# A change to a kernel

A Trainium2 kernel in raw Bass. Each change is traced through the code before it is run; then its result is given, and at the end why.

## The inputs

The reference program's inputs, by name, type and shape:

~~~text
L0_attn_hidden_states: float32 [4, 1024, 128]
L0_attn_w_q: float32 [1024, 128]
L0_attn_w_k: float32 [256, 128]
L0_attn_w_v: float32 [256, 128]
L0_attn_w_o: float32 [128, 1024]
L0_attn_w_kgen: float32 [3, 128]
L0_attn_b_kgen: float32 [3]
L0_attn_w_conv: float32 [128, 1, 3]
L0_attn_b_conv: float32 [128]
L0_ffn_Wr: float32 [128, 8]
L0_ffn_br: float32 [8]
L0_ffn_W1: float32 [8, 128, 512]
L0_ffn_b1: float32 [8, 512]
L0_ffn_W2: float32 [8, 512, 128]
L0_ffn_b2: float32 [8, 128]
L1_attn_Wqkv: float32 [1536, 128]
L1_attn_Wo: float32 [128, 512]
L1_ffn_router_w: float32 [128, 16]
L1_ffn_router_b: float32 [16]
L1_ffn_w1: float32 [16, 128, 256]
L1_ffn_b1: float32 [16, 256]
L1_ffn_w2: float32 [16, 256, 128]
L1_ffn_b2: float32 [16, 128]
~~~

## The kernel

This version passes the check below. Parts that the changes do not touch are left out, as marked.

~~~python
from contextlib import ExitStack
import numpy as np
import concourse.bass as bass
from concourse import mybir
F32, BF16, F16, U32 = (mybir.dt.float32, mybir.dt.bfloat16, mybir.dt.float16, mybir.dt.uint32)
ALU = mybir.AluOpType
ACT = mybir.ActivationFunctionType
AX = mybir.AxisListType.X
P = 128
BANK = 512
START = 1
EPS = 1e-5
def gated_layers(nc, x_in, w_q, w_k, w_v, w_o, w_kgen, b_kgen, w_conv, b_conv,
                 wr0, br0, w1_0, b1_0, w2_0, b2_0, w_qkv, w_o1, wr1, br1, w1_1, b1_1, w2_1, b2_1,
                 pos_t, out):
    B, S, C = x_in.shape
    D = 64
    NH = w_q.shape[0] // D
    NKV = w_k.shape[0] // D
    REP = NH // NKV
# ... lines 21 to 33 left out
    col, n = {}, 0
    for name, w in names:
        col[name] = n
        n += w.shape[0] * w.shape[1] // C
    WCOLS = n
    ctx = ExitStack()
    with ctx:
# ... lines 41 to 44 left out
        ps = ctx.enter_context(nc.psum_tensor("ps", [P, 8, BANK], F32))
# ... lines 46 to 48 left out
        big2 = sb("big2", [P, T, NH * D])
        wt = sb("wt", [P, WCOLS])
# ... lines 51 to 53 left out
        kst = sb("kst", [P, NKV, S], F16)
        kst2 = sb("kst2", [P, NKV, S], F16)
        vbd = sb("vbd", [P, NKV, T, OC])
        qhi = [sb(f"qhi{i}", [P, S], F16) for i in range(2)]
        q2 = [sb(f"q2{i}", [P, S], F16) for i in range(2)]
        wq_dup = [sb(f"wq_dup{i}", [P, P]) for i in range(2)]
        wk_dup = sb("wk_dup", [P, NKV, P])
# ... lines 61 to 97 left out
        acc = spare[:, 3 * S:3 * S + BANK].rearrange("p (t c) -> p t c", c=C)
        top8 = wk_dup[:].rearrange("p k c -> p (k c)")[:, 0:NT * 8].rearrange("p (t e) -> p t e", e=8)
        def named(*names):
            return [sem(name) for name in names]
        x_loaded = [sem(f"x_loaded{b}") for b in range(B)]
        expert_loaded = [sem(f"expert_loaded{b}") for b in range(B)]
        qkv_loaded, weights_loaded, small_loaded, stored = named("qkv_loaded", "weights_loaded", "small_loaded", "stored")
        ident_ready, pool_step, consts_ready, spread_ready, zeros_ready, chunks_ready = named(
            "ident_ready", "pool_step", "consts_ready", "spread_ready", "zeros_ready", "chunks_ready")
        w_psum, w_copied = named("w_psum", "w_copied")
        dve_step, centered, squared, var_ready, std_ready, normed, xt_psum, xt_copied = named(
            "dve_step", "centered", "squared", "var_ready", "std_ready", "normed", "xt_psum", "xt_copied")
        ctx_ready, dyn_psum, sig_ready, gate_psum, route_psum, route_ready = named(
            "ctx_ready", "dyn_psum", "sig_ready", "gate_psum", "route_psum", "route_ready")
# ... lines 112 to 119 stand in the diff
            "st_psum", "e_ready", "sum_step", "sum_ready", "z_psum", "zinv_ready", "zb_psum", "p_ready")
        pv_psum, o_ready, y_psum, prod_ready, x_ready = named(
            "pv_psum", "o_ready", "y_psum", "prod_ready", "x_ready")
        logits_psum, shifted, r_exp, share_ready, st_psum1, e_ready1 = named(
            "logits_psum", "shifted", "r_exp", "share_ready", "st_psum1", "e_ready1")
        ct_psum, ct_ready, b2_psum, b2_ready, b2_cleared, b2_loaded = named(
            "ct_psum", "ct_ready", "b2_psum", "b2_ready", "b2_cleared", "b2_loaded")
        experts1_loaded = [sem(f"experts1_loaded{g}") for g in range(4)]
        x_hi_ready, x_lo_ready, w_hi_ready, w_lo_ready, mid_hi_ready, mid_lo_ready = named(
            "x_hi_ready", "x_lo_ready", "w_hi_ready", "w_lo_ready", "mid_hi_ready", "mid_lo_ready")
        up_psum, up_ready, down_psum, acc_ready, gate1_ready, pos_loaded, ones_ready, masks_ready = named(
            "up_psum", "up_ready", "down_psum", "acc_ready", "gate1_ready", "pos_loaded", "ones_ready",
            "masks_ready")
        selectors_ready, v1_psum, v1_ready, qk_psum, qkf_ready, qk_hi, qk_ready = named(
# ... lines 134 to 139 left out
        flat2 = big2[:].rearrange("p a b -> p (a b)")
        up_w = flat1[:, 0:E1 * F1].rearrange("p (e f) -> p e f", e=E1)
        down_w = flat1[:, E1 * F1:2 * E1 * F1].rearrange("p (e f c) -> p e f c", e=E1, f=F1 // P)
        gate1 = flat2[:, 0:NT * C].rearrange("p (t c) -> p t c", c=C)
        FN = F1 // P * BANK
        mid1 = flat2[:, NT * C:NT * C + 2 * FN].rearrange("p (a f t) -> p a f t", a=2, f=F1 // P)
        mid_hi, mid_lo = [flat2[:, NT * C + (2 + i) * FN:NT * C + (3 + i) * FN].bitcast(F16)
                          .rearrange("p (a f t) -> p a f t", a=2, f=F1 // P) for i in range(2)]
        halves = vbd[:].rearrange("p k t c -> p (k t c)").bitcast(F16)
        up_hi = halves[:, 0:E1 * F1].rearrange("p (e f) -> p e f", e=E1)
        down_hi = halves[:, E1 * F1:2 * E1 * F1].rearrange("p (e f c) -> p e f c", e=E1, f=F1 // P)
        x_hi = kst[:].rearrange("p b s -> p (b s)")
        x_lo = kst2[:].rearrange("p b s -> p (b s)")
        GROUPS = 4
        PER = E1 // GROUPS
        small = flat1[:, 0:E1 * F1].bitcast(F16)
        whole_chunks = row_chunks[:].rearrange("p j q -> p (j q)").bitcast(F16)
        ORDER = {(0, 0): 0, (1, 0): 1, (0, 1): 2, (1, 1): 3, (0, 2): 4, (0, 3): 5, (1, 2): 6, (1, 3): 7}
        b2_blocks = [w[:, 0:4, :].rearrange("p a c -> p (a c)") for w in att_t]
        share_t = [wt[:, (T + 4 + b) * P:(T + 5 + b) * P] for b in range(B)]
# ... lines 160 to 174 left out
        words = ([wt[:, i * BANK:(i + 1) * BANK] for i in range(3)] + [hcur_odd[:, i * BANK:(i + 1) * BANK] for i in range(2)]
# ... lines 176 to 183 left out
        att1 = ([flat2[:, NT * C + i * S:NT * C + (i + 1) * S] for i in range(4)]
# ... lines 185 to 187 left out
        unused = wt[:, 0:2 * S].bitcast(F16)
        qhis = [qhi[0][:], qhi[1][:], unused[:, 0:S], unused[:, S:2 * S]]
        q2s = [q2[0][:], q2[1][:], unused[:, 2 * S:3 * S], unused[:, 3 * S:4 * S]]
        zinv1 = wk_dup[:].rearrange("p k c -> p (k c)")
        ones_half = wq_dup[0][:, 0:D]
        sums1 = [[att_t[half][:].rearrange("p f c -> p (f c)")[:, m * BANK:(m + 1) * BANK] for m in range(2)] for half in range(2)]
        xn = flat1[:, 0:NT * C].rearrange("p (t c) -> p t c", c=C)
        turned_x = [xnt[:, b, 1:S + 1].rearrange("p (t c) -> p t c", c=C) for b in range(B)]
        def normed_x(L, b):
            return xn[:, b * T:(b + 1) * T, :] if L == 0 else turned_x[b]
        sq = vbd[:].rearrange("p k t c -> p (k t c)")[:, 0:NT * C].rearrange("p (t c) -> p t c", c=C)
        last_sq = pos2.rearrange("p (t c) -> p t c", c=C)
        def squares(L, b):
            return last_sq if L and b == B - 1 else sq[:, b * T:(b + 1) * T, :]
        wraw = big2[:].rearrange("p a b -> p (a b)")[:, 0:WCOLS]
        fourth_region = flat2[:, 0:T * BANK].rearrange("p (u q) -> p u q", q=BANK)
        V = flat2[:, T * BANK:T * BANK + NKV * T * D].rearrange("p (g u d) -> p g u d", g=NKV, d=D)
        outs = flat2[:, 12 * BANK:14 * BANK].rearrange("p (a q) -> p a q", a=2)
        far_keys = flat2[:, 14 * BANK:16 * BANK].bitcast(F16).rearrange("p (g k) -> p g k", g=NKV)
        q_whole = flat2[:, 14 * BANK:16 * BANK].rearrange("p (a q) -> p a q", a=2)
        hmids = [spare[:, i * F0 // P * BANK:(i + 1) * F0 // P * BANK].rearrange("p (f t) -> p f t", f=F0 // P) for i in range(2)]
        gates_t = [flat1[:, i * BANK:(i + 1) * BANK] for i in range(2)]
        experts = flat1[:, NT * C:NT * C + 2 * B * F0].rearrange("p (w b f) -> p w b f", w=2, b=B)
        w1e = experts[:, 0]
        w2e = experts[:, 1].rearrange("p b (n c) -> p b n c", c=C)
        g_all = vbd[:].rearrange("p k t c -> p (k t c)")[:, 0:NT * C].rearrange("p (t c) -> p t c", c=C)
        hcurs = [hcur, hcur_odd]
        hperm = pos2
        sums = [w[:].rearrange("p f c -> p (f c)")[:, 0:BANK] for w in att_t]
        SLOTS = B * NH * 2
        U = S // P
        MROWS = slice(D, D + 32)
        turned = ps[:, 7, 0:P]
        z_ps = ps[:, 7, P:2 * P]
        s_ps = ps[:, 0:2, :].rearrange("p a b -> p (a b)")
        early_ps = ps[:, 6:8, :].rearrange("p a b -> p (a b)")
        W1B = S // BANK
        def wide(ap, n):
            shape = list(ap.shape) + [n]
            return ap.unsqueeze(len(ap.shape)).to_broadcast(shape)
        def head_of(h):
            pair = h // 2 % (NH // 2)
            return h // (4 * NH // 2), 2 * pair + h % 2, pair // (REP // 2), h // NH % 2
        def weights_of(h):
# ... lines 232 to 240 stand in the diff
        DOWN_AT = {(-10, 0): (0, 0), (-10, 1): (0, 1), (-9, 0): (1, 0), (-9, 1): (1, 1), (-7, 1): (2, 0), (-7, 2): (2, 1),
                   (-6, 2): (3, 0), (-6, 3): (3, 1), (-4, 0): (4, 0), (-4, 1): (4, 1), (-3, 1): (5, 0), (-3, 2): (5, 1),
                   (-2, 2): (6, 0), (-2, 3): (6, 1), (-1, 1): (7, 0), (-1, 2): (7, 1)}
        TURN_AT = {(-9, 2): 0, (-7, 0): 1, (-5, 2): 2, (-3, 0): 3, (-3, 3): 4, (-1, 0): 5, (-1, 1): 6, (-1, 3): 7}
        def shared_of(h):
            if h % (2 * NH) not in SHARED:
                return None
# ... lines 248 to 253 stand in the diff
            return h // 2 - 2 if 0 <= h // 2 - 2 < SLOTS // 2 else None
        def x_bank(L, u):
            return 6 + u % 2 if L and u // W1B == B - 1 else u % 2
        def chain(signal, ins, eng, tally):
            tally[0] += 1
            ins.then_inc(signal, 1)
            eng.wait_ge(signal, tally[0])
        def place_of(s):
            half, blk = (0, s) if s < HALF else (1, s - HALF)
            return half, blk, max(0, blk - half * HALF) * P
        def sum_count(k, s, m):
            return k * 22 + 2 * (s if s < HALF else s - 1) + m + 1
        block = ctx.enter_context(nc.Block())
        @block.sync
        def _(sp):
# ... lines 269 to 271 left out
            def load_weight(name, w, signal):
                dst = wraw[:, col[name]:col[name] + w.shape[0] * w.shape[1] // C]
# ... lines 274 to 307 left out
            sp.wait_ge(pv_psum, (SLOTS // 2 - 1) * U)
            for g in range(GROUPS):
                some = slice(g * PER, (g + 1) * PER)
# ... lines 311 to 326 left out
        def _(pool):
            step = [0]
            chain(pool_step, nc.gpsimd.memset(ident[:], 0.0), pool, step)
            nc.gpsimd.affine_select(out=ident[:], in_=ident[:], compare_op=ALU.not_equal, fill=1.0, base=0,
                                    pattern=[[-1, P]], channel_multiplier=1).then_inc(ident_ready, 1)
            nc.gpsimd.memset(xnt[:, :, 0:1], 0.0)
            nc.gpsimd.memset(xnt[:, :, S + 1:S + 2], 0.0)
            nc.gpsimd.memset(third[:], 1.0 / 3.0).then_inc(consts_ready, 1)
            chain(pool_step, nc.gpsimd.memset(carry[:], 1.0), pool, step)
            nc.gpsimd.memset(carry[:, :, 0:1], 0.0).then_inc(masks_ready, 1)
            nc.gpsimd.memset(kst2[:], 0.0)
            nc.gpsimd.memset(q2[0][:], 0.0)
            nc.gpsimd.memset(q2[1][:], 0.0).then_inc(zeros_ready, 1)
            chain(pool_step, nc.gpsimd.memset(mask_qk[:], 0.0), pool, step)
            chain(pool_step, nc.gpsimd.memset(mask_kq[:], 0.0), pool, step)
            nc.gpsimd.affine_select(out=mask_qk[:], in_=mask_qk[:], compare_op=ALU.is_ge, fill=MASKED, base=0,
# ... lines 343 to 358 stand in the diff
                i, cols = q_place(h)
                pool.wait_ge(q_hi, h + 1)
                if h >= 4:
                    pool.wait_ge(st_psum, (h - 3) * U)
                nc.gpsimd.tensor_tensor(q2[i][0:D, cols], q_whole[0:D, h % 2], qhi[i][0:D, cols],
                                        ALU.subtract).then_inc(q_ready, 1)
            def sum_units(h, u):
                e, w = weights_of(h), sums[h % 2]
                if u == 1 and h >= 2:
                    pool.wait_ge(z_psum, h - 1)
                pool.wait_ge(e_ready, h * U + u + 1)
                if u > 1:
                    pool.wait_ge(sum_step, h * (U - 2) + u - 1)
                last = nc.gpsimd.tensor_tensor(w, e[:, 0] if u == 1 else w, e[:, u], ALU.add)
                last.then_inc(sum_step if u < U - 1 else sum_ready, 1)
            permute(0)
            for h in range(-4, SLOTS):
# ... lines 376 to 385 left out
                if h % (2 * NH) == NH + 2 and h // (2 * NH) + 1 < B and h > 0:
                    permute(h // (2 * NH) + 1)
            def smaller_x(b):
                pool.wait_ge(x_hi_ready, b + 1)
                nc.gpsimd.tensor_tensor(x_lo[:, b * S:(b + 1) * S], xnt[:, b, 1:S + 1], x_hi[:, b * S:(b + 1) * S],
                                        ALU.subtract).then_inc(x_lo_ready, 1)
            def smaller_weights(which, g):
                n, some = ORDER[which, g], slice(g * PER, (g + 1) * PER)
                whole, leading = ((up_w, up_hi), (down_w.rearrange("p e f c -> p e (f c)"),
# ... lines 395 to 400 left out
                nc.gpsimd.tensor_tensor(lesser_group(which, g).rearrange("p (e f) -> p e f", e=PER), whole[:, some, :],
                                        leading[:, some, :], ALU.subtract).then_inc(w_lo_ready, 1)
# ... lines 403 to 427 left out
            nc.gpsimd.memset(kst2[0:D, 0:2, :], 0.0).then_inc(ones_ready, 1)
            pool.wait_ge(up_psum, T * E1 * 2)
            nc.gpsimd.memset(kst2[0:D, 2:4, :], 0.0).then_inc(ones_ready, 1)
# ... lines 431 to 469 left out
        def _(act):
# ... lines 471 to 477 left out
            def copy_x(L, b):
                for u in range(b * W1B, (b + 1) * W1B):
                    act.wait_ge(xt_psum, L * B * W1B + u + 1)
                    nc.scalar.copy(xnt[:, b, bass.ds(1 + u % W1B * BANK, BANK)],
                                   ps[:, x_bank(L, u), :]).then_inc(xt_copied, 1)
            def copy_weights(u):
                act.wait_ge(w_psum, u + 1)
                nc.scalar.copy(wt[:, u * BANK:(u + 1) * BANK], ps[:, 2 if u % 2 == 0 else 6, :]).then_inc(w_copied, 1)
            def sigmoids(i):
                some = slice(0, 2) if i == 0 else slice(2, B)
# ... lines 488 to 491 left out
            def hidden(i, part):
                b = i // W1B
# ... lines 494 to 501 left out
            def gate_half(i):
# ... lines 503 to 505 left out
                nc.scalar.activation(gates_t[i % 2], ps[:, 6, :], ACT.Silu, bias=b2e[:, i // W1B:i // W1B + 1]).then_inc(gt_ready, 1)
# ... lines 507 to 535 left out
            def whole_queries(k):
                act.wait_ge(q_psum, k + 1)
                if k:
                    act.wait_ge(q_ready, 2 * k)
                    act.wait_ge(q_hi, 2 * k)
                nc.scalar.mul(q_whole[0:D, 0], ps[0:D, 7, :], SCALE)
                nc.scalar.mul(q_whole[0:D, 1], ps[D:P, 7, :], SCALE).then_inc(q_copied, 1)
            def q_leading(h):
                i, cols = q_place(h)
                act.wait_ge(q_copied, h // 2 + 1)
                if h >= 4:
                    act.wait_ge(q_ready, h - 3)
                    act.wait_ge(st_psum, (h - 3) * U)
                nc.scalar.copy(qhi[i][0:D, cols], q_whole[0:D, h % 2])
                nc.scalar.copy(qhi[i][D:P, cols], q_whole[0:D, h % 2]).then_inc(q_hi, 1)
            def max_rows(h):
                i, cols = q_place(h)
                act.wait_ge(mt_psum, h + 1)
                if h >= 4:
                    act.wait_ge(st_psum, (h - 3) * U)
                for t in range(HALF):
                    c0 = cols.start + t * P
                    last = nc.scalar.mul(q2[i][MROWS, c0:c0 + P], turned[32 * t:32 * t + 32, :], 0.5)
                last.then_inc(mt_ready, 1)
            def exps(h, u):
                act.wait_ge(st_psum, h * U + u + 1)
                if h >= 4:
                    act.wait_ge(pv_psum, (h // 2 - 2) * U + u + 1)
                nc.scalar.activation(weights_of(h)[:, u, :], ps[:, 2 + u % 2, :], ACT.Exp).then_inc(e_ready, 1)
            def copy_shared(h):
# ... lines 566 to 583 stand in the diff
                    act.wait_ge(y_psum, k - 1)
                nc.scalar.mul(outs[:, k % 2], ps[:, 4, :], 1.0 / (NCH + 1e-9)).then_inc(o_ready, 1)
            def leading_x(b):
                act.wait_ge(xt_copied, B * W1B + (b + 1) * W1B)
                nc.scalar.copy(x_hi[:, b * S:(b + 1) * S], xnt[:, b, 1:S + 1]).then_inc(x_hi_ready, 1)
            def leading_weights(which, g):
                some = slice(g * PER, (g + 1) * PER)
                act.wait_ge(experts1_loaded[g], 16 * 3)
                if which and g == GROUPS - 2:
                    act.wait_ge(x_ready, 2 * B)
                whole, half = ((up_w, up_hi), (down_w, down_hi))[which]
                nc.scalar.copy(half[:, some], whole[:, some]).then_inc(w_hi_ready, 1)
            def routing_exp(i):
                some = slice(0, NT - T) if i == 0 else slice(NT - T, NT)
                act.wait_ge(shifted, i + 1)
                nc.scalar.activation(rt[1][:, some, :], rt[0][:, some, :], ACT.Exp).then_inc(r_exp, 1)
            def copy_shares(b):
# ... lines 601 to 603 left out
                nc.scalar.copy(share_t[b], turned).then_inc(ct_ready, 1)
            def bias_of(u):
                act.wait_ge(b2_psum, u + 1)
                nc.scalar.copy(gate1[:, 4 * u:4 * u + 4, :].rearrange("p a b -> p (a b)"), ps[:, 6, :]).then_inc(b2_ready, 1)
            def middle(n):
                e = n % E1
                for f in range(F1 // P):
# ... lines 611 to 613 left out
                    if n == 0 and f == 0:
                        act.wait_ge(pv_psum, SLOTS // 2 * U)
# ... lines 616 to 622 left out
                nc.scalar.copy(mid_hi[:, e % 2], mid1[:, e % 2]).then_inc(mid_hi_ready, 1)
            def copy_values1(n):
# ... lines 625 to 628 left out
                nc.scalar.copy(v1[b % 2][:, t, :], ps[:, 6 if b else 7, :]).then_inc(v1_ready, 1)
            def leading(k, m, half):
                j, cols = k % 2 * 2 + m, slice(half * BANK, (half + 1) * BANK)
# ... lines 632 to 635 left out
                nc.scalar.copy(kst[D:P, j, cols], qkf[m][D:P, cols])
                nc.scalar.copy(kst2[D:P, j, cols], qkf[m][D:P, cols])
                nc.scalar.mul(qhis[j][0:D, cols], qkf[m][0:D, cols], SCALE)
                nc.scalar.mul(qhis[j][D:P, cols], qkf[m][0:D, cols], SCALE).then_inc(qk_hi, 1)
# ... lines 640 to 682 left out
            for h in range(-11, SLOTS + 4):
# ... lines 684 to 692 left out
                if h > 2 * NH and h % (2 * NH) == 7:
                    square(1, h // (2 * NH) - 1)
# ... lines 695 to 789 left out
        def _(dve):
# ... lines 791 to 793 left out
            def mean(L, b):
                tiles = slice(b * T, (b + 1) * T)
# ... lines 796 to 801 left out
            def centre(L, b):
                tiles = slice(b * T, (b + 1) * T)
                nc.vector.tensor_tensor(normed_x(L, b), x_sb[:, tiles, :], wide(stat[:, 1, tiles], C),
                                        ALU.subtract).then_inc(centered, 1)
            def variance(L, b):
                tiles = slice(b * T, (b + 1) * T)
# ... lines 808 to 811 left out
            def rescale(L, b):
                tiles = slice(b * T, (b + 1) * T)
# ... lines 814 to 818 left out
            def context(b):
                dve.wait_ge(xt_copied, W1B * (b + 1))
# ... lines 821 to 829 left out
            def gate_taps(i):
                some = slice(0, 2) if i == 0 else slice(2, B)
# ... lines 832 to 837 left out
            def convolve(b, k):
                wg, hc = lambda k: conv_wg[:, b, k:k + 1], hcurs[b % 2]
                if k == 0:
                    if b >= 2:
                        dve.wait_ge(perm_ready, b - 1)
                        dve.wait_ge(q_psum, (b - 1) * NH)
                    nc.vector.tensor_scalar(hc[:], xnt[:, b, 1:S + 1], wg(1), wg(3), ALU.mult,
                                            ALU.add).then_inc(conv_step, 1)
                else:
                    dve.wait_ge(conv_step, b * 2 + k)
                    first = 0 if k == 1 else 2
                    nc.vector.scalar_tensor_tensor(out=hc[:], in0=xnt[:, b, first:first + S], scalar=wg(first),
                                                   in1=hc[:], op0=ALU.mult,
                                                   op1=ALU.add).then_inc(conv_step if k == 1 else conv_ready, 1)
            def keys_rest(h):
                what, b, g, i = shared_of(h)
# ... lines 854 to 862 stand in the diff
                    dve.wait_ge(mt_psum, h - 1)
                nc.vector.tensor_reduce(negm[h % 2][:, t, 0:16], s_ps.rearrange("p (u c r) -> p c u r", u=U, c=NCH),
                                        mybir.AxisListType.XY, ALU.max, negate=True).then_inc(s_max, 1)
            def invert(h):
                dve.wait_ge(z_psum, h + 1)
                if h:
                    dve.wait_ge(zb_psum, h)
                nc.vector.reciprocal(zinv[:], z_ps).then_inc(zinv_ready, 1)
            def normalize(h, i):
                e = weights_of(h)[:, 2 * i:2 * i + 2, :]
                dve.wait_ge(zb_psum, h + 1)
                nc.vector.tensor_tensor(e, e, ps[:, 5, :].unsqueeze(1).to_broadcast([P, 2, BANK]),
                                        ALU.mult).then_inc(p_ready, 1)
            def add_gated(n):
                tiles = slice(n * HALF, (n + 1) * HALF)
                dve.wait_ge(y_psum, (n + 1) * NH // 2)
                dve.wait_ge(g_ready, n + 1)
                nc.vector.tensor_tensor(g_all[:, tiles, :], ps[:, 6, :].rearrange("p (t c) -> p t c", c=C),
                                        g_all[:, tiles, :], ALU.mult).then_inc(prod_ready, 1)
                dve.wait_ge(prod_ready, n + 1)
                nc.vector.tensor_tensor(x_sb[:, tiles, :], x_sb[:, tiles, :], g_all[:, tiles, :], ALU.add).then_inc(x_ready, 1)
            def shift_logits(i):
                some = slice(0, NT - T) if i == 0 else slice(NT - T, NT)
                n = some.stop - some.start
# ... lines 887 to 894 stand in the diff
                do(nc.vector.tensor_tensor(rt[0][:, some, :], logits, rb, ALU.add))
                do(nc.vector.tensor_reduce(row, rt[0][:, some, :], AX, ALU.max))
                nc.vector.tensor_tensor(rt[0][:, some, :], rt[0][:, some, :], wide(row, E1), ALU.subtract).then_inc(shifted, 1)
            def share_out(b):
                some = slice(b * T, (b + 1) * T)
                n = some.stop - some.start
                part = [w[:, some, :] for w in rt]
                total, inverse, above = stat[:, 1, some], stat[:, 2, some], stat[:, 3, some]
                dve.wait_ge(r_exp, b // (B - 1) + 1)
                do(nc.vector.tensor_reduce(total, part[1], AX, ALU.add))
                do(nc.vector.reciprocal(inverse, total))
                do(nc.vector.tensor_tensor(part[2], part[1], wide(inverse, E1), ALU.mult))
                for t in range(some.start, some.stop):
# ... lines 908 to 924 left out
            def gate_tiles(i):
                dve.wait_ge(gx_psum, i + 1)
                dve.wait_ge(var_ready, i // W1B + 1)
# ... lines 928 to 968 left out
            for h in range(-11, SLOTS + 6):
# ... lines 970 to 977 left out
                if h == -6:
                    do(nc.vector.tensor_copy(ident_h[:], ident[:]))
                    dve.wait_ge(zeros_ready, 1)
                    for kv in range(NKV):
                        last = nc.vector.tensor_copy(kst2[MROWS, kv, :].rearrange("p (u c r) -> p u c r", u=U, c=NCH),
                                                     wide(row_chunk[MROWS, :].unsqueeze(1).to_broadcast([32, U, NCH]), P // NCH))
# ... lines 984 to 1012 left out
                if h % 2 and pair_left(h) is not None and pair_left(h) % (NH // 2) == NH // 2 - 1:
                    add_gated(pair_left(h) // (NH // 2))
                if 0 < h < SLOTS - 2 * NH and h % (2 * NH) in range(NH - 3, NH):
                    convolve(h // (2 * NH) + 1, h % (2 * NH) - NH + 3)
                if 2 * NH < h < SLOTS:
                    if h % (2 * NH) == 4:
                        mean(1, h // (2 * NH) - 1)
                    if h % (2 * NH) == 6:
                        centre(1, h // (2 * NH) - 1)
                    if h % (2 * NH) == 8:
                        variance(1, h // (2 * NH) - 1)
# ... lines 1024 to 1026 left out
            def split_middle(n):
                dve.wait_ge(mid_hi_ready, n + 1)
                nc.vector.tensor_tensor(mid_lo[:, n % 2], mid1[:, n % 2], mid_hi[:, n % 2],
                                        ALU.subtract).then_inc(mid_lo_ready, 1)
            def add_expert(n):
                k, e = n // E1, n % E1
                dve.wait_ge(down_psum, n + 1)
                dve.wait_ge(share_ready, k // W1B + 1)
                if e == 0 and k:
                    dve.wait_ge(b2_ready, k + 1)
                for t in range(4):
                    i = n * 4 + t
                    whole, part = gate1[:, k * 4 + t, :], ps[:, 4 + e % 2, t * C:(t + 1) * C]
# ... lines 1040 to 1044 left out
                    else:
                        nc.vector.scalar_tensor_tensor(
                            out=whole if e == E1 - 1 else acc[:, t, :], in0=part, scalar=weight,
                            in1=whole if e == 0 else acc[:, t, :], op0=ALU.mult, op1=ALU.add).then_inc(acc_ready, 1)
# ... lines 1049 to 1052 left out
            def add_positions(k, m, half):
                cols = slice(half * BANK, (half + 1) * BANK)
# ... lines 1055 to 1059 left out
                nc.vector.tensor_tensor(qkf[m][:, cols], ps[:, 7, :], pos2[:, cols], ALU.add).then_inc(qkf_ready, 1)
            def rest(k, m, half):
                j, cols = k % 2 * 2 + m, slice(half * BANK, (half + 1) * BANK)
                dve.wait_ge(qk_hi, 4 * k + 2 * m + half + 1)
                nc.vector.tensor_tensor(kst[0:D, j, cols], qkf[m][D:P, cols], kst[D:P, j, cols], ALU.subtract)
                nc.vector.scalar_tensor_tensor(out=q2s[j][D:P, cols], in0=qkf[m][0:D, cols], scalar=SCALE,
                                               in1=qhis[j][0:D, cols], op0=ALU.mult, op1=ALU.subtract).then_inc(qk_ready, 1)
# ... lines 1067 to 1077 left out
            def selectors(j):
                dve.wait_ge(ones_ready, j // 2 + 1)
                nc.vector.tensor_scalar(kst2[0:32, j, :], ident[0:32, 16 * (j % 2):16 * (j % 2) + 1].to_broadcast([32, S]),
# ... lines 1081 to 1122 left out
            def add_gated1(b, half):
                n = 2 * b + half
                tiles = slice(n * HALF, (n + 1) * HALF)
# ... lines 1126 to 1176 left out
        def _(pe):
            def turn_x(L, b):
                for u in range(b * W1B, (b + 1) * W1B):
# ... lines 1180 to 1183 left out
                    elif L or u >= 2:
                        pe.wait_ge(xt_copied, L * B * W1B + u - 1)
                    for i in range(4):
                        last = nc.tensor.transpose(ps[:, x_bank(L, u), i * P:(i + 1) * P], normed_x(L, b)[:, u % W1B * 4 + i, :],
                                                   ident[:])
                    last.then_inc(xt_psum, 1)
            def turn_weights(u):
                if u >= 2:
                    pe.wait_ge(w_copied, u - 1)
# ... lines 1193 to 1213 left out
            def hidden(i, part):
                b, half = i // W1B, i % W1B
# ... lines 1216 to 1224 left out
            def gate_half(i, part):
# ... lines 1226 to 1228 left out
                for f in range(2 * part, 2 * part + 2):
                    last = nc.tensor.matmul(ps[:, 6, :], w2e[:, i // W1B, f, :], hmids[i % 2][:, f, :],
# ... lines 1231 to 1241 left out
                last.then_inc(gx_psum, 1)
            def fill(h, q):
                if (h, q) in TURN_AT:
                    turn_gate(TURN_AT[h, q])
                if (h, q) in UP_AT:
                    hidden(*UP_AT[h, q])
                if (h, q) in DOWN_AT:
                    gate_half(*DOWN_AT[h, q])
            def bank_free(h):
                for s in (h - 1, h - 2):
                    if pair_asked(s) is not None:
                        pe.wait_ge(q_copied, pair_asked(s) + 1)
                        break
# ... lines 1255 to 1264 stand in the diff
                    pe.wait_ge(mt_ready, h + 2)
                if 0 <= h - 1 < SLOTS:
                    pe.wait_ge(zinv_ready, h)
            def project_shared(h):
                what, b, g, i = shared_of(h)
                bank_free(h)
# ... lines 1271 to 1283 stand in the diff
                b, head, g, half = head_of(2 * k)
                bank_free(h)
                bank_turned(h)
                pe.wait_ge(conv_ready, b + 1)
                nc.tensor.matmul(ps[:, 7, :], wt[:, col["q"] + head * D:col["q"] + (head + 2) * D],
                                 hcurs[b % 2][:, half * BANK:(half + 1) * BANK], start=True,
                                 stop=True).then_inc(q_psum, 1)
            def scores(h, t):
                b, head, g, half = head_of(h)
# ... lines 1293 to 1304 stand in the diff
                    pe.wait_ge(mt_ready, h)
                if h >= 3:
                    pe.wait_ge(zinv_ready, h - 2)
                bank_free(h - 1)
                nc.tensor.transpose(turned, negm[h % 2][:].rearrange("p a b -> p (a b)"), ident[:]).then_inc(mt_psum, 1)
            def turned_scores(h, u):
                g = head_of(h)[2]
                i, cols = q_place(h)
                if u == 0:
                    pe.wait_ge(mt_ready, h + 1)
                    pe.wait_ge(q_ready, h + 1)
                if h * U + u >= 2:
                    pe.wait_ge(e_ready, h * U + u - 1)
                dst = ps[:, 2 + u % 2, :]
                nc.tensor.matmul(dst, kst[:, g, u * P:(u + 1) * P], qhi[i][:, cols], start=True, stop=False)
                nc.tensor.matmul(dst, kst2[:, g, u * P:(u + 1) * P], q2[i][:, cols], start=False,
                                 stop=True).then_inc(st_psum, 1)
# ... lines 1322 to 1324 left out
                    pe.wait_ge(zinv_ready, h)
                bank_free(h + 1)
                if h + 2 < SLOTS:
                    pe.wait_ge(mt_ready, h + 3)
                for j in range(4):
                    last = nc.tensor.matmul(ps[32 * j:32 * j + 32, 7, P:2 * P], chunk_rows[:], sums[h % 2][:, j * P:(j + 1) * P],
                                            start=True, stop=True)
                last.then_inc(z_psum, 1)
            def spread_inverse(h):
                pe.wait_ge(zinv_ready, h + 1)
                if h:
                    pe.wait_ge(p_ready, h * 4)
                for j in range(4):
                    last = nc.tensor.matmul(ps[:, 5, j * P:(j + 1) * P], row_chunks[:, j, :], zinv[:], start=True, stop=True)
# ... lines 1339 to 1346 stand in the diff
                for m in range(2):
                    last = nc.tensor.matmul(ps[m * D:(m + 1) * D, 4, :], V[:, g, u, :], weights_of(2 * k + m)[:, u, :],
                                            start=(u == 0), stop=(u == U - 1))
                last.then_inc(pv_psum, 1)
            def quarter(h, q):
                k, u = (h // 2 - 2, 5 + q) if h % 2 == 0 and q < 3 else (h // 2 - 1, 0 if h % 2 == 0 else 1 + q)
                if 0 <= k < SLOTS // 2:
                    products(k, u)
            def route_tokens(b):
                pe.wait_ge(xt_copied, (B + b + 1) * W1B)
                pe.wait_ge(pos_loaded, 16 * 4)
                if b == 0:
                    pe.wait_ge(zinv_ready, SLOTS)
                    pe.wait_ge(mt_ready, SLOTS)
# ... lines 1361 to 1367 left out
            def up(n):
                k, e = n // E1, n % E1
                if n == 0:
                    pe.wait_ge(xt_copied, (2 * B - 1) * W1B)
                if n == 1:
                    pe.wait_ge(e_ready, SLOTS * U)
                if e == 0:
                    pe.wait_ge(x_lo_ready, k // W1B + 1)
                if k == 0:
                    pe.wait_ge(w_lo_ready, ORDER[0, e // PER] + 1)
                for f in range(F1 // P):
# ... lines 1379 to 1381 left out
                    tokens = slice(k * BANK, (k + 1) * BANK)
# ... lines 1383 to 1406 left out
            def turn_shares(b):
                pe.wait_ge(share_ready, b + 1)
                if b == 0:
                    pe.wait_ge(shifted, 1)
                    pe.wait_ge(st_psum, SLOTS * U)
                else:
                    pe.wait_ge(ct_ready, b)
                if b == 2:
                    pe.wait_ge(xt_copied, 2 * B * W1B)
# ... lines 1416 to 1418 left out
            def bias_of(u):
                pe.wait_ge(ct_ready, u // W1B + 1)
# ... lines 1421 to 1425 left out
                if u == 2:
                    pe.wait_ge(xt_copied, 2 * B * W1B)
                nc.tensor.matmul(ps[:, 6, :], share_t[u // W1B], b2_blocks[u % W1B], start=True, stop=True).then_inc(b2_psum, 1)
            def project_output(k):
                f = k % (NH // 2)
                pe.wait_ge(o_ready, k + 1)
                if f == 0 and k:
                    pe.wait_ge(prod_ready, k // (NH // 2))
                for t in range(HALF):
                    last = nc.tensor.matmul(ps[:, 6, t * C:(t + 1) * C], outs[:, k % 2, t * P:(t + 1) * P],
                                            wt[:, col["o"] + f * P:col["o"] + (f + 1) * P],
                                            start=(f == 0 and t == 0), stop=(f == NH // 2 - 1 and t == HALF - 1))
# ... lines 1438 to 1451 left out
            def project_values1(n, bank):
# ... lines 1453 to 1459 left out
                wv = wt[:, col["qkv"]:col["qkv"] + NH1 * 3 * D].rearrange("p (h d) -> p h d", h=NH1)
                nc.tensor.matmul(ps[:, bank, :], xnt[:, b, 1 + t * P:1 + (t + 1) * P], wv[:, :, 2 * D:3 * D], start=True,
                                 stop=True).then_inc(v1_psum, 1)
                asked["values"] += 1
            def project(k, m, half):
# ... lines 1465 to 1468 left out
                nc.tensor.matmul(ps[:, 7, :], wt[:, col["qkv"] + head * 3 * D:col["qkv"] + head * 3 * D + 2 * D],
# ... lines 1470 to 1472 left out
            def scores1(k, m, t):
# ... lines 1474 to 1487 left out
                if t >= HALF:
                    nc.tensor.matmul(ps[:, first, :], query, kst[:, j, 0:BANK], start=True, stop=True)
                bank, c0 = (first + m, 0) if t < HALF else (first + 1, BANK)
                d = (t + 1) * P - c0
                nc.tensor.matmul(ps[:, bank, 0:d], query, kst[:, j, c0:c0 + d], start=True, stop=False)
# ... lines 1493 to 1498 left out
            def turned_scores1(k, s, m):
# ... lines 1500 to 1505 left out
                keys = slice(blk * P, (blk + 1) * P)
                queries = slice(half * BANK + c0, (half + 1) * BANK)
# ... lines 1508 to 1513 left out
                nc.tensor.matmul(dst, kst[:, j, keys], qhis[j][:, queries], start=True, stop=False)
                last = nc.tensor.matmul(dst, kst2[:, j, keys], q2s[j][:, queries], start=False, stop=not diagonal)
# ... lines 1516 to 1523 left out
            turn_x(0, 0)
            turn_x(0, 1)
            pe.wait_ge(small_loaded, 16 * 6)
            pe.wait_ge(consts_ready, 1)
            pe.wait_ge(weights_loaded, 16 * 3)
            turn_weights(3)
            turn_weights(4)
            ask(0)
            turn_weights(5)
            turn_weights(6)
            turn_x(0, 2)
            spread_gate(0)
            turn_weights(7)
            turn_weights(8)
# ... lines 1538 to 1544 stand in the diff
                    turn_x(0, 3)
                if h == -9:
                    ask(1)
                if h == -8:
                    spread_gate(1)
                if h == -1:
                    pe.wait_ge(spread_ready, 1)
                    pe.wait_ge(chunks_ready, 1)
                    pe.wait_ge(zeros_ready, 1)
                if h == 0:
                    pe.wait_ge(g_ready, B * W1B)
                if here:
                    turned_scores(h, 0)
                    turned_scores(h, 1)
# ... lines 1559 to 1655 left out
            def project_output1(b, half):
                pe.wait_ge(att1_ready, 2 * (4 * b + 3) + half + 1)
                bank6_free()
                for t in range(half * HALF, (half + 1) * HALF):
                    for f in range(4):
                        last = nc.tensor.matmul(ps[:, 6, t % HALF * C:(t % HALF + 1) * C], att1[(4 * b + f) % 6][:, t * P:(t + 1) * P],
                                                wt[:, col["o1"] + f * P:col["o1"] + (f + 1) * P],
# ... lines 1663 to 1794 left out
~~~

## The check

Each version is built for the chip and then run in the instruction-level simulator with its race detector on. The run must end, and the outputs must be finite and agree with the reference within bounds. A version can fail by a data race, a semaphore race, a deadlock, NaN or inf, wrong values, a read of memory that it has not written, or a refusal by the build. The simulator fills memory that was never written with NaN and refuses most reads of bytes that still belong to an earlier tile. The race detector takes semaphore waits and drains, with what follows from them, as order. Queue order serves between TensorE's matmuls and transposes, except in the row-tile case below; on another engine it does not order a compute instruction's write after an earlier compute instruction's read, whatever the distance. It also counts as data races, when nothing orders them, two engines on one PSUM bank and 32-partition quadrant, reads included; two matmuls from different row tiles of one tiling mode into one bank and quadrant; and two Pool instructions in which different Q7 cores both read or both write the same 16 partitions, the cores being counted from each operand's start partition. A wait on an engine's compute instruction covers its earlier compute instructions. Most reads of SBUF or PSUM bytes last written under another tensor's name are refused, padding included.

## Change 1, to the kernel above

~~~diff
--- before.py
+++ after.py
@@ -112,8 +112,8 @@
         conv_ready, conv_step = named("conv_ready", "conv_step")
         f1_psum, f1_ready, f2_psum, gt_ready, gx_psum, g_ready, gates_ready = named(
             "f1_psum", "f1_ready", "f2_psum", "gt_ready", "gx_psum", "g_ready", "gates_ready")
-        wk_ready, perm_ready, k_psum, k_hi, k_ready, v_psum, v_ready, q_psum, q_copied, q_hi, q_ready = named(
-            "wk_ready", "perm_ready", "k_psum", "k_hi", "k_ready", "v_psum", "v_ready", "q_psum", "q_copied", "q_hi",
+        perm_ready, k_psum, k_hi, k_ready, v_psum, v_ready, q_psum, q_copied, q_hi, q_ready = named(
+            "perm_ready", "k_psum", "k_hi", "k_ready", "v_psum", "v_ready", "q_psum", "q_copied", "q_hi",
             "q_ready")
         s_psum, s_max, mt_psum, mt_ready = named("s_psum", "s_max", "mt_psum", "mt_ready")
         st_psum, e_ready, sum_step, sum_ready, z_psum, zinv_ready, zb_psum, p_ready = named(
@@ -232,9 +232,8 @@
             return (big1[:, 0], big1[:, 1], big3[:], fourth_region)[h % 4]
         def q_place(h):
             return h % 4 // 2, slice(h % 2 * BANK, (h % 2 + 1) * BANK)
-        SHARED = {1: ("key", 2, 1), 3: ("value", 1, 0), 5: ("key", 3, 0), 7: ("key", 3, 1), 9: ("value", 2, 0),
-                  11: ("value", 3, 0), 21: ("key", 0, 0), 23: ("key", 0, 1), 25: ("key", 1, 0), 27: ("key", 1, 1),
-                  29: ("value", 0, 0), 31: ("key", 2, 0)}
+        SHARED = {1: ("key", 2, 0), 3: ("key", 2, 1), 7: ("value", 2, 0), 9: ("value", 2, 1), 25: ("key", 0, 0), 27: ("key", 0, 1),
+                  29: ("value", 0, 0), 31: ("value", 0, 1)}
         UP_AT = {(-11, 2): (1, 0), (-11, 3): (1, 1), (-8, 0): (2, 0), (-8, 1): (2, 1), (-8, 2): (3, 0), (-8, 3): (3, 1),
                  (-6, 0): (4, 0), (-6, 1): (4, 1), (-5, 0): (5, 0), (-5, 1): (5, 1), (-4, 2): (6, 0), (-4, 3): (6, 1),
                  (-2, 0): (7, 0), (-2, 1): (7, 1)}
@@ -248,6 +247,12 @@
             what, g, i = SHARED[h % (2 * NH)]
             b = h // (2 * NH) + (1 if h % (2 * NH) > NH else 0)
             return (what, b, g, i) if 0 <= b < B else None
+        def shared_count(what, b, g, i):
+            return b * 4 + g // 2 * 2 + i + 1
+        def near(g):
+            return slice(0, D) if g % 2 == 0 else slice(D, P)
+        def far(g):
+            return near(g + 1)
         def pair_asked(h):
             return h // 2 + 2 if h % 2 == 0 and 0 <= h // 2 + 2 < SLOTS // 2 else None
         def pair_left(h):
@@ -343,16 +348,10 @@
                                     pattern=[[-1, P]], channel_multiplier=1)
             chain(pool_step, nc.gpsimd.affine_select(out=mask_kq[:], in_=mask_kq[:], compare_op=ALU.is_ge, fill=MASKED,
                                                      base=0, pattern=[[1, P]], channel_multiplier=-1), pool, step)
-            pool.wait_ge(w_copied, 3)
-            for kv in range(NKV):
-                wk = wt[:, col["k"] + kv * D:col["k"] + (kv + 1) * D]
-                nc.gpsimd.tensor_copy(wk_dup[:, kv, 0:D], wk)
-                last = nc.gpsimd.tensor_copy(wk_dup[:, kv, D:P], wk)
-            last.then_inc(wk_ready, 1)
             def permute(b):
                 pool.wait_ge(conv_ready, b + 1)
                 if b:
-                    pool.wait_ge(v_psum, b * NKV)
+                    pool.wait_ge(v_psum, shared_count("value", b - 1, 2, 1))
                 nc.gpsimd.tensor_copy(hperm.rearrange("p (u c r) -> p c u r", u=U, c=NCH),
                                       hcurs[b % 2][:].rearrange("p (c u r) -> p c u r", u=U, c=NCH)).then_inc(perm_ready, 1)
             def q_rest(h):
@@ -566,18 +565,22 @@
                 what, b, g, i = shared_of(h)
                 if what == "key":
                     cols = slice(i * BANK, (i + 1) * BANK)
-                    act.wait_ge(k_psum, (b * NKV + g) * W1B + i + 1)
+                    act.wait_ge(k_psum, shared_count(what, b, g, i))
                     if b:
-                        act.wait_ge(st_psum, ((b - 1) * 2 * NH + NH + 4 * g + 4) * U)
-                    nc.scalar.copy(kst[:, g, cols], ps[:, 7, :])
-                    if i:
-                        nc.scalar.copy(far_keys[D:P, g, :], ps[D:P, 7, :])
-                    nc.scalar.copy(kst2[0:D, g, cols], ps[0:D, 7, :]).then_inc(k_hi, 1)
+                        act.wait_ge(st_psum, ((b - 1) * 2 * NH + NH + 4 * (g + 1) + 4) * U)
+                    for kv in (g, g + 1):
+                        whole = ps[near(kv), 7, :]
+                        nc.scalar.copy(kst[near(kv), kv, cols], whole)
+                        if i:
+                            nc.scalar.copy(far_keys[far(kv), kv, :], whole)
+                        last = nc.scalar.copy(kst2[0:D, kv, cols], whole)
+                    last.then_inc(k_hi, 1)
                 else:
-                    act.wait_ge(v_psum, b * NKV + g + 1)
+                    act.wait_ge(v_psum, shared_count(what, b, g, i))
                     if b:
-                        act.wait_ge(pv_psum, ((b - 1) * NH + NH // 2 + 2 * g + 2) * U)
-                    nc.scalar.copy(V[:, g].rearrange("p u d -> p (u d)"), ps[:, 7, :]).then_inc(v_ready, 1)
+                        act.wait_ge(pv_psum, ((b - 1) * NH + NH // 2 + 2 * (g + 1) + 2) * U)
+                    nc.scalar.copy(V[:, g:g + 2, 4 * i:4 * i + 4, :].rearrange("p g u d -> p u g d"),
+                                   ps[:, 7, :].rearrange("p (u g d) -> p u g d", u=4, g=2)).then_inc(v_ready, 1)
             def output(k):
                 act.wait_ge(pv_psum, (k + 1) * U)
                 if k >= 2:
@@ -854,9 +857,10 @@
                 if what != "key":
                     return
                 cols = slice(i * BANK, (i + 1) * BANK)
-                dve.wait_ge(k_hi, (b * NKV + g) * W1B + i + 1)
-                nc.vector.tensor_tensor(kst[D:P, g, cols], ps[D:P, 7, :], kst[D:P, g, cols],
-                                        ALU.subtract).then_inc(k_ready, 1)
+                dve.wait_ge(k_hi, shared_count(what, b, g, i))
+                for kv in (g, g + 1):
+                    last = nc.vector.tensor_tensor(kst[far(kv), kv, cols], ps[near(kv), 7, :], kst[near(kv), kv, cols], ALU.subtract)
+                last.then_inc(k_ready, 1)
             def maxima(h, t):
                 dve.wait_ge(s_psum, h * HALF + t + 1)
                 if t == 0 and h >= 2:
@@ -887,8 +891,8 @@
                 dve.wait_ge(logits_psum, 3 if i == 0 else 4)
                 dve.wait_ge(pos_loaded, 16 * 4)
                 dve.wait_ge(q_psum, SLOTS // 2)
-                dve.wait_ge(v_psum, B * NKV)
-                dve.wait_ge(k_psum, B * NKV * W1B)
+                dve.wait_ge(v_psum, shared_count("value", B - 1, 2, 1))
+                dve.wait_ge(k_psum, shared_count("key", B - 1, 2, 1))
                 logits = ps[:, 7, :].rearrange("p (t e) -> p t e", e=E1)[:, some, :]
                 rb = br1_sb[:].unsqueeze(1).to_broadcast([P, n, E1])
                 row = stat[:, 0, some]
@@ -1255,10 +1259,7 @@
                 for s in (h - 1, h - 2, h - 3, h - 4):
                     if shared_of(s) is not None:
                         what, b, g, i = shared_of(s)
-                        if what == "key":
-                            pe.wait_ge(k_ready, (b * NKV + g) * W1B + i + 1)
-                        else:
-                            pe.wait_ge(v_ready, b * NKV + g + 1)
+                        pe.wait_ge(k_ready if what == "key" else v_ready, shared_count(what, b, g, i))
                         break
             def bank_turned(h):
                 if 0 <= h + 1 < SLOTS:
@@ -1271,13 +1272,13 @@
                 bank_turned(h)
                 pe.wait_ge(perm_ready, b + 1)
                 if what == "key":
-                    nc.tensor.matmul(ps[:, 7, :], wk_dup[:, g, :], hperm[:, i * BANK:(i + 1) * BANK], start=True,
-                                     stop=True).then_inc(k_psum, 1)
+                    nc.tensor.matmul(ps[:, 7, :], wt[:, col["k"] + g * D:col["k"] + (g + 2) * D], hperm[:, i * BANK:(i + 1) * BANK],
+                                     start=True, stop=True).then_inc(k_psum, 1)
                 else:
-                    wv = wt[:, col["v"] + g * D:col["v"] + (g + 1) * D]
-                    for u in range(U):
-                        last = nc.tensor.matmul(ps[:, 7, u * D:(u + 1) * D], hperm[:, u * P:(u + 1) * P], wv, start=True,
-                                                stop=True)
+                    wv = wt[:, col["v"] + g * D:col["v"] + (g + 2) * D]
+                    for u in range(4):
+                        last = nc.tensor.matmul(ps[:, 7, u * P:(u + 1) * P], hperm[:, (4 * i + u) * P:(4 * i + u + 1) * P], wv,
+                                                start=True, stop=True)
                     last.then_inc(v_psum, 1)
             def queries(h):
                 k = pair_asked(h)
@@ -1293,12 +1294,12 @@
                 i, cols = q_place(h)
                 if t == 0:
                     pe.wait_ge(q_hi, h + 1)
-                    pe.wait_ge(k_ready, (b * NKV + g + 1) * W1B)
+                    pe.wait_ge(k_ready, shared_count("key", b, g, 1))
                 if h or t:
                     pe.wait_ge(s_max, h * HALF + t)
                 tile = slice(cols.start + t * P, cols.start + (t + 1) * P)
-                nc.tensor.matmul(ps[:, 0, :], qhi[i][0:D, tile], kst[0:D, g, 0:BANK], start=True, stop=True)
-                nc.tensor.matmul(ps[:, 1, :], qhi[i][D:P, tile], far_keys[D:P, g, :], start=True, stop=True).then_inc(s_psum, 1)
+                nc.tensor.matmul(ps[:, 0, :], qhi[i][near(g), tile], kst[near(g), g, 0:BANK], start=True, stop=True)
+                nc.tensor.matmul(ps[:, 1, :], qhi[i][far(g), tile], far_keys[far(g), g, :], start=True, stop=True).then_inc(s_psum, 1)
             def turn_maxima(h):
                 pe.wait_ge(s_max, (h + 1) * HALF)
                 if h:
@@ -1339,8 +1340,9 @@
                 last.then_inc(zb_psum, 1)
             def products(k, u):
                 b, head, g, half = head_of(2 * k)
+                if u % 4 == 0:
+                    pe.wait_ge(v_ready, shared_count("value", b, g, u // 4))
                 if u == 0:
-                    pe.wait_ge(v_ready, b * NKV + g + 1)
                     if k:
                         pe.wait_ge(o_ready, k)
                 pe.wait_ge(p_ready, (2 * k + 1) * 4 + u // 2 + 1)
@@ -1538,7 +1540,6 @@
             hidden(0, 0)
             hidden(0, 1)
             pe.wait_ge(w_copied, WCOLS // BANK)
-            pe.wait_ge(wk_ready, 1)
             for h in range(-11, SLOTS + 6):
                 here, more, late = 0 <= h < SLOTS, 0 <= h + 2 < SLOTS, 0 <= h - 1 < SLOTS
                 if h == -10:
~~~

### Trace

1. The hunks, in order.
   - Semaphores: `wk_ready` is no longer created.
   - `SHARED`: eight entries replace twelve. A key or value entry now serves heads g and g+1, with g in {0, 2} and i in {0, 1}.
   - Helpers: `shared_count`, `near` and `far` are new.
   - Pool: the copies into `wk_dup` go. `permute` takes its `v_psum` count from `shared_count`.
   - ScalarE `copy_shared`: reads PSUM bank 7 and writes `kst`, `far_keys`, `kst2` and `V` for two heads.
   - VectorE `keys_rest`: two subtractions. `shift_logits`: final counts from `shared_count`.
   - TensorE: `bank_free`, `project_shared`, `scores` and `products` get new counts and operands, and the `wk_ready` wait is removed.

2. Counts. `shared_count` returns `b * 4 + g // 2 * 2 + i + 1`.
   - Keys for b=0 come from slots 25-32=-7, 27-32=-5, 1 and 3, which give counts 1, 2, 3, 4. For b=1 the slots are 25, 27, 33, 35, giving 5 to 8.
   - Values for b=0 come at -3, -1, 7, 9 with counts 1 to 4. The last batch ends at 4B in both cases, which `shift_logits` waits for.
   - `scores` waits with (g, 1): g=0 or 1 gives 4b+2, and g=2 or 3 gives 4b+4.
   - `products` waits at u=0 for i=0 and at u=4 for i=1.
   - `permute(1)` runs at h=18 (`NH + 2`), after the value at slot 9, and waits for 4. All of these agree.

3. The removed block. `wk_dup` was read by the key matmul, which now takes `wt[:, col["k"] + g * D:col["k"] + (g + 2) * D]`, 128 columns. TensorE still has `pe.wait_ge(w_copied, WCOLS // BANK)` before the loop, so `wt` is complete. Every printed use of `wk_ready` goes with it. `top8` and `zinv1` still alias `wk_dup`; their writers are left out.

4. Projection values. Key output partitions 0-63 hold head g and 64-127 hold head g+1, which is what `near(g)` and `near(g + 1)` select. The value matmuls write columns u*128 to (u+1)*128 of bank 7, four times, 512 fp32 in all. Each is a single matmul with `start=True` over disjoint columns; the Trainium skill's PSUM page says that clearing affects bits and not data, so nothing is lost. The copy views bank 7 as (u g d) = 4·2·64, and the destination is permuted to the same p, u, g, d. Shapes close.

5. VectorE `keys_rest`. For odd kv, `kst[far(kv)]` is partitions 0-63, while both inputs are at 64-127. Only one input is in PSUM, and the inputs start in the same quadrant. Values: whole minus leading half, stored in the other half. `qhi` carries the query in both halves, so the 128-row product is still right. ScalarE's reads of bank 7 end at `k_hi`, which is on the last copy, before VectorE reads the bank. This closes.

6. Row tiles in `scores`. For odd g, bank 0 is written from rows 64-127 and bank 1 from rows 0-63, the reverse of even g. Could two row tiles meet in one bank? Each (h, t) first waits `s_max` for the preceding tile, and that reduction itself waited for `s_psum` on the second matmul, which covers the first. `pe.wait_ge(s_max, h * HALF + t)` closes it.

7. `far_keys`: which bytes? `far_keys = flat2[:, 14 * BANK:16 * BANK].bitcast(F16)` as (g k), and `q_whole = flat2[:, 14 * BANK:16 * BANK]` as (a q). They share the same columns. Before the change `far_keys` was used only at `[D:P]` and `q_whole` only at `[0:D]`, so partitions kept them apart. Now `far(1)` = `near(2)` = partitions 0-63. Head 1's 512 f16 values fill fp32 columns 256-511 of the region, which is `q_whole[0:D, 0, 256:512]`. Head 3's fill `q_whole[0:D, 1, 256:512]`. The definitions are unchanged by the diff. Both views lie in `big2`, so the rule on another tensor's name does not apply.

8. Does some wait keep the two uses apart? Take slot 3, key (b=0, g=2, i=1).
   - `project_shared(3)` calls `bank_free(3)`. With s=2, `pair_asked(2)` = 3, so it waits `q_copied` >= 4: `whole_queries(3)` has put heads 6 and 7 in `q_whole`.
   - `copy_shared(3)` waits only `k_psum` >= 4, since b=0 skips the `st_psum` wait. It then writes `far_keys[0:D, 3, :]`, over the second half of head 7's query.
   - Head 7's query is read by ScalarE `q_leading(7)` and by Pool `q_rest(7)`. Pool waits `q_hi` >= 8.
   - Which wait would put the copy after Pool's read? It would need `q_ready` >= 8, and `whole_queries` itself waits `q_ready` for this purpose. `copy_shared` has none, and TensorE waits `q_ready` >= 8 only in `turned_scores(7)`, four slots later.

9. Could the left-out order of ScalarE calls save it? If `q_leading(7)` is issued before the copy, ScalarE's own read and Pool's read precede the write with no wait on `q_hi` or `q_ready` in the copy. TensorE's nearest demand for `q_hi` >= 8 is `scores(7, 0)`. If it is issued after the copy, it reads what the copy wrote; the query is then overwritten as well. Either order is a fault.

10. The other direction. `scores` for h=4 to 7 has g=1 and reads `far_keys[0:D, 1, :]`, written at slot -5. `whole_queries(0)`, for heads 0 and 1, follows and overwrites those columns with `q_whole[0:D, 0]`. So the keys of head 1 are gone before they are read, on every schedule. Later `whole_queries` calls write while TensorE may be reading: `whole_queries(3)` waits `q_psum`, `q_ready` and `q_hi`, none of which reports `scores(5, t)` finished. The exact TensorE place is left out.

11. Other reuse. For b >= 1 the `kst` overwrite waits for heads through g+1, and `V` waits `pv_psum` the same way with g+1. Both are widened correctly.

12. Weighing. The counts, projection and row tiles hold. The fault is `far_keys[0:D]` on top of `q_whole[0:D]`. Wrong scores, or even NaN from fp32 bits read as f16, would follow, but the race detector should meet the unordered accesses first: the query writes against TensorE's key reads. The forecast is a data race.

Verdict before the run: it fails with a data race (chance of passing: 3 in 100).

### Result

The version produced NaN or inf.

~~~text
NonfiniteError: big2 has 512 nan elements, 1.5625%
~~~

## Trying a fix

Steps 7 and 10 found it: `far_keys[0:D]` lies on `q_whole[0:D]`. The 512 NaNs in `big2`, 1.5625% of 32768, fit one 64-by-512 f16 read in `scores`. Odd heads need another source; `kst2[0:D, g, BANK:S]` already holds those keys.

~~~diff
--- before.py
+++ after.py
@@ -572,5 +572,5 @@
                         whole = ps[near(kv), 7, :]
                         nc.scalar.copy(kst[near(kv), kv, cols], whole)
-                        if i:
+                        if i and kv == g:
                             nc.scalar.copy(far_keys[far(kv), kv, :], whole)
                         last = nc.scalar.copy(kst2[0:D, kv, cols], whole)
@@ -1300,5 +1300,6 @@
                 tile = slice(cols.start + t * P, cols.start + (t + 1) * P)
                 nc.tensor.matmul(ps[:, 0, :], qhi[i][near(g), tile], kst[near(g), g, 0:BANK], start=True, stop=True)
-                nc.tensor.matmul(ps[:, 1, :], qhi[i][far(g), tile], far_keys[far(g), g, :], start=True, stop=True).then_inc(s_psum, 1)
+                distant = far_keys[D:P, g, :] if g % 2 == 0 else kst2[0:D, g, BANK:S]
+                nc.tensor.matmul(ps[:, 1, :], qhi[i][far(g), tile], distant, start=True, stop=True).then_inc(s_psum, 1)
             def turn_maxima(h):
                 pe.wait_ge(s_max, (h + 1) * HALF)
~~~

Even heads keep `far_keys[D:P]`, odd heads read `kst2[0:D]`, so `q_whole[0:D]` is left alone. `k_ready` follows `k_hi`, which covers the `kst2` copy; the `st_psum` wait before a later overwrite covers `scores` too. No count or allocation changes. The remaining risk is a hidden fault: a left-out wait with an old key or value count, or a reader of `wk_dup`. A pass is likely. Chance of passing: 86 in 100.

The patched version passed the check.

The pass confirms that keeping odd heads out of `far_keys` and reading them from `kst2[0:D, g, BANK:S]` is enough; the two hunks were tested only together, and the patched version was not run on a chip. The patch cures the fault and adds no wait. It keeps the paired projections and the opposite row tiles, and drops the odd heads' `far_keys` copy.

## Why change 1 failed

Two views of one buffer may share columns only while they keep to different partitions, or while each write follows the last read of the other view's data. The rule comes from the code's aliasing. Before the change, `far_keys[D:P, g, :]` against `q_whole[0:D, ...]` was the protection: no printed wait holds `whole_queries` back until keys lying under `q_whole` have been read. A chip would be harmed too: the keys are lost by ordered writes (not run).

The trace in hindsight. Step 12 went wrong. Step 10 had the real cause, "So the keys of head 1 are gone before they are read, on every schedule", and step 12 even named "NaN from fp32 bits read as f16". It then assumed "the race detector should meet the unordered accesses first". That put a possible race over a certain loss.

The order was printed: in `bank_free(-4)` the slot -5 entry yields `k_ready` >= 2, so `whole_queries(0)` overwrites in proper order and no race is needed. Step 10 did not quote that wait. About one in 32 low halves of fp32 words has an all-ones fp16 exponent, so NaN was practically certain in the first g=1 read.

The overwrite in steps 8 and 9 at slot 3 lies later than the overwrite of the keys written at slot -5, and the run does not show it. The patched version lacks it, because head 3's keys are no longer written to `far_keys`. The counts in step 2 hold on a recount.

To carry over. When a change moves a write to other partitions of an aliased buffer, check every view of those columns on the new partitions. If an ordered overwrite leaves fp32 bits to be read as fp16, expect NaN and rank that above a merely possible race.
